# A change to a kernel

A Trainium2 kernel in raw Bass. Each change is traced through the code before it is run; then its result is given, and at the end why.

## The inputs

From the reference program:

~~~python
kernel_name = 'mk_flamingo_gated_d1_seqx_r8_f01f62'
~~~

The reference program's inputs, by name, type and shape:

~~~text
x: float32 [4, 256, 256]
fside_BxS2xS2_0: float32 [4, 256, 256]
ctx_1024: float32 [4, 256, 128]
g_xattn: float32 [1]
g_ffn: float32 [1]
L0_ffn_expert_wealth: float32 [8]
L0_ffn_conf_W: float32 [8, 256]
L0_ffn_conf_b: float32 [8]
L0_ffn_base_gate: float32 [256, 896]
L0_ffn_base_up: float32 [256, 896]
L0_ffn_base_down: float32 [896, 256]
L0_ffn_gate_A: float32 [8, 256, 64]
L0_ffn_gate_B: float32 [8, 64, 896]
L0_ffn_up_A: float32 [8, 256, 64]
L0_ffn_up_B: float32 [8, 64, 896]
L0_ffn_down_A: float32 [8, 896, 64]
L0_ffn_down_B: float32 [8, 64, 256]
~~~

## The kernel

This version passes the check below. Parts that the changes do not touch are left out, as marked.

~~~python
from contextlib import ExitStack
import concourse.bass as bass
from concourse import mybir
ALU = mybir.AluOpType
ACT = mybir.ActivationFunctionType
F32 = mybir.dt.float32
F32R = mybir.dt.float32r
I32 = mybir.dt.int32
U32 = mybir.dt.uint32
BF16 = mybir.dt.bfloat16
AX_X = mybir.AxisListType.X
P = 128
# ... lines 13 to 17 left out
GE = 2
def pair_tiles(pairs, groups):
    return (pairs + groups * (P - 1)) // P
def products_of(m):
    def split_product(outs, hi, lo, whi, wlo, first, last):
        n = len(outs)
        for i in range(n):
            m.matmul(outs[i], hi, whi[i], start=first, stop=False, skip_group_check=True)
        for i in range(n):
            m.matmul(outs[i], hi, wlo[i], start=False, stop=False, skip_group_check=True)
        for i in range(n):
            ins = m.matmul(outs[i], lo, whi[i], start=False, stop=last, skip_group_check=True)
        return ins
    return split_product
def build(nc, x, fside, ctxw, g_xattn, g_ffn, wealth, conf_W, conf_b,
          base_gate, base_up, base_down, gate_A, gate_B, up_A, up_B, down_A, down_B, xn, gun, yg, out):
    NB, S, H = x.shape
    I2 = ctxw.shape[2]
    E, _, R = gate_A.shape
    I = base_gate.shape[1]
    ER = E * R
    SCALING = 16.0 / 64.0
    TB = S // P
    NT = NB * TB
    HC, EC, IC = H // P, ER // P, I // P
    IH = I // 2
    K = 2
    NG = K * NT
    PAIRS = NG * P
    G = E // GE
    GR = GE * R
    PT = pair_tiles(PAIRS, G)
# ... lines 50 to 53 left out
    with stack:
        def sem(name):
            return stack.enter_context(nc.semaphore(name))
# ... lines 57 to 66 left out
        WdA_hi = sb("WdA_hi", [P, IC, G, GR], F32R)
        WdA_lo = sb("WdA_lo", [P, IC, G, GR], F32R)
# ... lines 69 to 78 left out
        pair_share = sb("pair_share", [P, PT])
# ... lines 80 to 85 left out
        with part1:
# ... lines 87 to 127 left out
            ptile = s1("ptile", [P, NG])
            prow = s1("prow", [P, NG])
# ... lines 130 to 138 left out
            attile = s1("attile", [P, NG, PT])
            attrib = s1("attrib", [P, NG, 4, PT], BF16)
# ... lines 141 to 144 left out
            best = s1("best", [P, 2, NT])
            key = s1("key", [P, NT])
            tiebreak = s1("tiebreak", [P, E])
            dif = s1("dif", [P, NT])
            part = s1("part", [P, 3, NG], BF16)
            rest = s1("rest", [P, 2, NG])
            quant = ExitStack()
            with quant:
                q1 = sb("q1", [P, NB, 4, H], F32, quant)
# ... lines 154 to 159 left out
            with quant:
                x2T_hi = sb("x2T_hi", [P, NB, 4, H], F32R, quant)[:, :, 2:4, :]
# ... lines 162 to 165 left out
            with quant:
                atrow = sb("atrow", [P, NG, P], BF16, quant)
        part2 = ExitStack()
        with part2:
            def s2(name, shape, dt=F32):
                return sb(name, shape, dt, part2)
            xin = s2("xin", [P, H])
            xT_hi = s2("xT_hi", [P, HC, P], F32R)
            xT_lo = s2("xT_lo", [P, HC, P], F32R)
            xa = s2("xa", [P, 2, GE, R])
            xaT_hi = s2("xaT_hi", [P, 2, P], F32R)
            xaT_lo = s2("xaT_lo", [P, 2, P], F32R)
            Wd_hi = s2("Wd_hi", [P, IC, H + GR], F32R)
            Wd_lo = s2("Wd_lo", [P, IC, H + GR], F32R)
            gb = s2("gb", [P, I])
            hbuf = s2("hbuf", [P, I])
            hT_hi = s2("hT_hi", [P, IC, P], F32R)
            hT_lo = s2("hT_lo", [P, IC, P], F32R)
            zb = s2("zb", [P, GE, R])
            zT_hi = s2("zT_hi", [P, P], F32R)
            zT_lo = s2("zT_lo", [P, P], F32R)
            yb = s2("yb", [P, 2, H])
# ... lines 188 to 195 left out
        with psum:
            pG = ps("pG", [P, 2, 512], F32, psum)
            pU = ps("pU", [P, 2, 512], F32, psum)
            pT = ps("pT", [P, 2, 512], F32, psum)
            pY = ps("pY", [P, 512], F32, psum)
# ... lines 201 to 222 left out
        s_conf, s_resid, s_wlo2 = sem("s_conf"), sem("s_resid"), sem("s_wlo2")
        s_logit, s_sig, s_dif, s_share = sem("s_logit"), sem("s_sig"), sem("s_dif"), sem("s_share")
        s_zero, s_warm, s_rounder = sem("s_zero"), sem("s_warm"), sem("s_rounder")
        s_before, s_onesb, s_iota = sem("s_before"), sem("s_onesb"), sem("s_iota")
# ... lines 227 to 233 stand in the diff
        s_xT, s_xhi, s_xlo = sem("s_xT"), sem("s_xhi"), sem("s_xlo")
        s_A, s_xac, s_xaT, s_xahi, s_xalo = sem("s_A"), sem("s_xac"), sem("s_xaT"), sem("s_xahi"), sem("s_xalo")
        s_g, s_u, s_silu, s_h = sem("s_g"), sem("s_u"), sem("s_silu"), sem("s_h")
        s_hT, s_hhi, s_hlo = sem("s_hT"), sem("s_hhi"), sem("s_hlo")
# ... lines 238 to 244 stand in the diff
        def add(moves, hi, lo, width):
            chunks.append((moves, hi, lo, width))
        def add_rows(source, hi, lo):
            for i in range(2):
                cols = slice(i * IH, (i + 1) * IH)
                add([(view(len(chunks))[:, 0:IH], source[:, cols])], hi[:, cols], lo[:, cols], IH)
# ... lines 251 to 253 left out
        for c in range(HC):
            for gu, w in enumerate((gate_A, up_A)):
                add([(view(len(chunks)).rearrange("p (e r) -> p e r", e=E), w[:, c * P:(c + 1) * P, :].rearrange("e h r -> h e r"))],
                    WA_hi[:, c, gu].rearrange("p g r -> p (g r)"), WA_lo[:, c, gu].rearrange("p g r -> p (g r)"), ER)
        CH_A = len(chunks)
        for gu, w in enumerate((gate_B, up_B)):
            for g in range(G):
                add_rows(w[GE * g:GE * (g + 1)].rearrange("e r i -> (e r) i"), WB_hi[:, gu, g, :], WB_lo[:, gu, g, :])
        CH_B = len(chunks)
        for c in range(IC):
            add([(view(len(chunks)).rearrange("p (e r) -> p e r", e=E), down_A[:, c * P:(c + 1) * P, :].rearrange("e i r -> i e r"))],
                WdA_hi[:, c].rearrange("p g r -> p (g r)"), WdA_lo[:, c].rearrange("p g r -> p (g r)"), ER)
        CH_DA = len(chunks)
        for g in range(0, G, 2):
            add([(view(len(chunks)).rearrange("p (g h) -> p g h", g=2), down_B[GE * g:GE * (g + 2)].rearrange("(g a) r h -> (a r) g h", a=GE))],
                WdB_hi[:, g:g + 2, :].rearrange("p g h -> p (g h)"), WdB_lo[:, g:g + 2, :].rearrange("p g h -> p (g h)"), 2 * H)
        CH_1 = len(chunks)
        for c0 in range(0, IC, 2):
            c1 = min(c0 + 2, IC)
            w = (c1 - c0) * H
            add([(view(len(chunks))[:, 0:w].rearrange("p (c h) -> p c h", h=H),
                  base_down[c0 * P:c1 * P, :].rearrange("(c p) h -> p c h", p=P))],
                Wd_hi[:, c0:c1, 0:H], Wd_lo[:, c0:c1, 0:H], w)
# ... lines 277 to 280 left out
        PRE = NT - 2
# ... lines 282 to 287 left out
        def _(sp):
            xv = x.rearrange("b (j p) h -> p (b j) h", p=P)
            for b in range(NB):
                sp.dma_start(xs_all[:, 2 * b:2 * b + 2, :], xv[:, 2 * b:2 * b + 2, :]).then_inc(d_x[b], 16)
            for b in range(NB):
                sp.wait_ge(d_x[b], 16)
            for n, (moves, _, _, _) in enumerate(chunks):
                if n >= RING:
                    sp.wait_ge(s_wlo, min(n - RING + 1, CH_1))
                for dst, src in moves:
                    sp.dma_start(dst, src).then_inc(d_raw[n % RING], 16)
            ov = out.rearrange("b (j p) h -> b p j h", p=P)
            for b in range(NB):
# ... lines 301 to 307 stand in the diff
            g.memset(ident[:, :], 0.0).then_inc(s_zero, 1)
            for i, value in enumerate((-0.5, 0.5)):
                g.memset(expo[:, i:i + 1], value).then_inc(s_expo, 1)
            for i, value in enumerate((ROUND, -ROUND)):
# ... lines 312 to 328 left out
            def split_lo(n):
                _, hi, lo, width = chunks[n]
                src = raw[:, n % RING, 0:width]
                if n >= CH_1:
                    src = src.rearrange("p (c h) -> p c h", h=H)
# ... lines 334 to 341 left out
            exponents = expo[:, :].unsqueeze(1).to_broadcast([P, HC, 2])
            def rstd_of(b):
                pool.wait_ge(s_var, b + 1)
                vs = mv[:, TB * b:TB * (b + 1), 1]
                g.tensor_scalar(vs, vs, LN_EPS, None, ALU.add).then_inc(s_eps, 1)
                pool.wait_ge(s_eps, b + 1)
                g.tensor_tensor(rstd[:, TB * b:TB * (b + 1)], vs, expo[:, 0:1].to_broadcast([P, TB]), ALU.pow).then_inc(s_rstd, 1)
            def roots(b):
                pool.wait_ge(s_ratio, b + 1)
                g.tensor_tensor(s_rs[:, b], ratio1[:, b, :].unsqueeze(2).to_broadcast([P, HC, 2]), exponents, ALU.pow).then_inc(s_srs, 1)
            def roots2(b):
                pool.wait_ge(s_ratio2, b + 1)
                g.tensor_tensor(s_rs2[:, b, :], ratio2[:, b:b + 1].to_broadcast([P, 2]), expo[:, :], ALU.pow).then_inc(s_srs2, 1)
            def rstd2_of(b):
                pool.wait_ge(s_var2, b + 1)
                vs = mv2[:, TB * b:TB * (b + 1), 1]
                g.tensor_scalar(vs, vs, LN_EPS, None, ALU.add).then_inc(s_eps2, 1)
                pool.wait_ge(s_eps2, b + 1)
                g.tensor_tensor(rstd2[:, TB * b:TB * (b + 1)], vs, expo[:, 0:1].to_broadcast([P, TB]), ALU.pow).then_inc(s_rstd2, 1)
# ... lines 361 to 387 left out
            def gather(j):
                if j:
                    pool.wait_ge(s_xT, j)
                g.indirect_dma_start(out=xin[:, :], out_offset=None, in_=xn,
                                     in_offset=bass.IndirectOffsetOnAxis(ap=tok[:, j:j + 1], axis=0)).then_inc(d_xin, 16)
            def gather_base(j):
                if j >= 3:
                    pool.wait_ge(s_gadd, j - 2)
                    pool.wait_ge(s_uadd, j - 2)
                g.indirect_dma_start(out=bin_[:, j % 2].rearrange("p a i -> p (a i)"), out_offset=None, in_=gun,
# ... lines 398 to 413 stand in the diff
            pool.wait_ge(s_share, 3)
            gather(0)
            gather(1)
            for i in range(3):
# ... lines 418 to 433 stand in the diff
            wv = fside.rearrange("b (j p) h -> p b j h", p=P)
            cv = ctxw.rearrange("b (j p) h -> p b j h", p=P)
            a.dma_start(gin[:, 0:1], g_xattn.rearrange("(a e) -> a e", a=1).to_broadcast([P, 1])).then_inc(d_gates, 16)
            a.dma_start(gin[:, 1:2], g_ffn.rearrange("(a e) -> a e", a=1).to_broadcast([P, 1])).then_inc(d_gates, 16)
            for b in range(NB):
                a.dma_start(q1[:, b, 2:4, :], wv[:, b]).then_inc(d_w[b], 16)
            def split(count, end=CH_1):
                for _ in range(count):
# ... lines 442 to 446 left out
                    if n >= CH_1:
                        src = src.rearrange("p (c h) -> p c h", h=H)
# ... lines 449 to 462 left out
            a.dma_start(rows[:, 0, :], conf_b.rearrange("(a e) -> a e", a=1).to_broadcast([P, E])).then_inc(d_small, 16)
            a.dma_start(rows[:, 1, :], wealth.rearrange("(a e) -> a e", a=1).to_broadcast([P, E])).then_inc(d_small, 16)
# ... lines 465 to 508 left out
            def unit_out(u):
                t, gu, i = unit_of(u)
                act.wait_ge(s_made, u + 1)
                k = u // 2
                if u == 0:
                    act.wait_ge(s_mm1, NB)
                if k >= 3 and i == 0:
                    act.wait_ge(d_bn[k % 3], 16 * (k // 3))
                a.copy(brow[:, k % 3, i * IH:(i + 1) * IH], unit_bank(u)[:, 0:IH]).then_inc(s_copied, 1)
                if i == 1:
                    act.wait_ge(s_copied, u + 1)
                    a.dma_start(gun[t * P:(t + 1) * P, gu * I:(gu + 1) * I], brow[:, k % 3, :]).then_inc(d_bn[k % 3], 16)
            def base_out(t):
                for u in range(4 * t, 4 * t + 4):
                    unit_out(u)
# ... lines 524 to 563 left out
            unit_out(0)
            split(1)
            unit_out(1)
            unit_out(2)
            scale2(3)
            unit_out(3)
            unit_out(4)
# ... lines 571 to 573 left out
            unit_out(5)
# ... lines 575 to 579 left out
            unit_out(6)
            unit_out(7)
            split(1)
            unit_out(8)
            split(1)
            unit_out(9)
            x2_hi(3)
            split(1)
            unit_out(10)
            resid(3)
            unit_out(11)
            split(3)
            act.wait_ge(s_logit, 1)
            a.activation(bids[:, :, :], bids[:, :, :], ACT.Sigmoid).then_inc(s_sig, 1)
            for u in range(12, 20):
                unit_out(u)
                split(1)
# ... lines 597 to 603 stand in the diff
            act.wait_ge(s_share, 3)
            def x_hi(j):
                act.wait_ge(s_xT, j + 1)
                if not (isinstance(j, int) and j == 0):
# ... lines 608 to 610 left out
                a.copy(xT_hi[:, :, :].rearrange("p c q -> p (c q)"), pX[:, 0:H]).then_inc(s_xhi, 1)
            def xa_hi(j, first=False):
                act.wait_ge(s_xaT, j + 1)
                if not first:
                    act.wait_ge(s_u, j)
                a.copy(xaT_hi[:, :, :].rearrange("p a q -> p (a q)"), pX[:, H:H + 2 * P]).then_inc(s_xahi, 1)
            def group(j):
                src = gid[0:1, j:j + 1] if isinstance(j, int) else gid[0:1, bass.ds(j, 1)]
                return act.value_load(src, min_val=0, max_val=G - 1)
            def down_A_group(j, i, g):
                if isinstance(j, int) and j == 0:
                    act.wait_ge(s_wlo, CH_DA)
                else:
                    act.wait_ge(s_down, j)
                to, w = ((Wd_hi, WdA_hi), (Wd_lo, WdA_lo))[i]
                a.copy(to[:, :, H:H + GR], w[:, :, bass.ds(g, 1), :].rearrange("p c a r -> p c (a r)")).then_inc(s_Wd, 1)
            def silu(j):
                act.wait_ge(s_gadd, j)
                a.activation(gb[:, :], gb[:, :], ACT.Silu).then_inc(s_silu, 1)
            def h_hi(j, first=False):
                act.wait_ge(s_hT, j + 1)
                if not first:
                    act.wait_ge(s_down, j)
                a.copy(hT_hi[:, :, :].rearrange("p c q -> p (c q)"),
                       pT[:, :, :].rearrange("p a q -> p (a q)")[:, 0:I]).then_inc(s_hhi, 1)
            def z_hi(j, first=False):
                act.wait_ge(s_zT, j + 1)
                if not first:
                    act.wait_ge(s_y, j)
                a.copy(zT_hi[:, :], pX[:, 0:P]).then_inc(s_zhi, 1)
            def tile(j, back2=True, back3=True, last=False):
                g = group(j - 1)
# ... lines 643 to 645 left out
                down_A_group(j - 1, 0, g)
                down_A_group(j - 1, 1, g)
                if not last:
                    x_hi(j + 1)
                silu(j)
# ... lines 651 to 657 stand in the diff
            x_hi(1)
            for i in range(3):
                act.wait_ge(d_bn[i], 16 * len(range(i, 2 * NT, 3)))
# ... lines 661 to 677 stand in the diff
            v = nc.vector
            chains = [0]
            s_chain = sem("s_chain")
            def link(ins):
# ... lines 682 to 692 left out
            def w_max(b):
                dve.wait_ge(s_wT, b + 1)
                v.tensor_reduce(amx[:, 1, b, :], A[4 + b][:, :].rearrange("p (c s) -> p c s", c=HC), AX_X, ALU.max,
# ... lines 696 to 699 left out
            def reciprocals(am, rc, low):
                link(v.tensor_scalar(rc, am, EPS, None, ALU.max))
                link(v.reciprocal(rc, rc))
                link(v.tensor_scalar(low, rc, EPS, EPS * EPS, ALU.mult, ALU.max))
            def x_norm(b):
                dve.wait_ge(s_rstd, b + 1)
                for t in range(TB * b, TB * (b + 1)):
                    v.tensor_scalar(q1[:, b, t % TB, :], xs_all[:, t, :], mv[:, t, 0:1], rstd[:, t:t + 1],
                                    ALU.subtract, ALU.mult).then_inc(s_xn, 1)
            def x_max(b):
                dve.wait_ge(s_xT1, b + 1)
                v.tensor_reduce(amx[:, 0, b, :], A[b][:, :].rearrange("p (c s) -> p c s", c=HC), AX_X, ALU.max,
                                apply_absolute_value=True).then_inc(s_xamax, 1)
            def quotient(b):
                dve.wait_ge(s_xamax, b + 1)
                for c in range(HC):
                    ins = v.tensor_scalar(ratio1[:, b, c:c + 1], amx[:, 0, b, c:c + 1], rc1[:, b, c:c + 1], low1[:, b, c:c + 1],
                                          ALU.mult, ALU.max)
                ins.then_inc(s_ratio, 1)
            def smooth(b):
# ... lines 720 to 722 left out
                for w in range(2):
                    qv = q1[:, b, 2 * w:2 * w + 2, :]
                    v.tensor_tensor(qv, qv, A[b][:, w * H:(w + 1) * H].unsqueeze(1).to_broadcast([P, 2, H]), ALU.mult).then_inc(s_smooth, 1)
                for w in range(2):
                    dve.wait_ge(s_smooth, 2 * b + 2)
                    v.tensor_reduce(A[b][:, 2 * w:2 * w + 2], q1[:, b, 2 * w:2 * w + 2, :], AX_X, ALU.max,
                                    apply_absolute_value=True).then_inc(s_am1, 1)
                dve.wait_ge(s_am1, 2 * b + 2)
                link(v.tensor_scalar(sc1[:, b, :], A[b][:, 0:4], EPS, 1.0 / QMAX, ALU.max, ALU.mult))
                v.reciprocal(inv1[:, b, :], sc1[:, b, :]).then_inc(s_inv1, 1)
            def deq1(b):
# ... lines 734 to 737 left out
                for j in range(TB):
                    ins = v.scalar_tensor_tensor(out=hq[:, b % 2, j, :], in0=A[b][:, j * S:(j + 1) * S],
                                                 scalar=sc1[:, b, j:j + 1], in1=rowb[:, 0, :], op0=ALU.mult, op1=ALU.mult)
                ins.then_inc(s_deq1, 1)
            def act_up(b):
                dve.wait_ge(s_sg, b + 1)
                v.tensor_tensor(q2[:, b, 0:2, :], A[4 + b][:, 0:2 * I2].rearrange("p (j q) -> p j q", j=TB), hq[:, b % 2, :, I2:2 * I2], ALU.mult).then_inc(s_a, 1)
            def c_max(b):
                dve.wait_ge(s_cT, b + 1)
                v.tensor_reduce(amx2[:, 1, b:b + 1], A[4 + b][:, 0:S], AX_X, ALU.max, apply_absolute_value=True).then_inc(s_camax, 1)
# ... lines 748 to 750 left out
            def a_max(b):
                dve.wait_ge(s_aT, b + 1)
                link(v.tensor_reduce(amx2[:, 0, b:b + 1], A[b][:, 0:S], AX_X, ALU.max, apply_absolute_value=True))
                v.tensor_scalar(ratio2[:, b:b + 1], amx2[:, 0, b:b + 1], rc2[:, b:b + 1], low2[:, b:b + 1],
                                ALU.mult, ALU.max).then_inc(s_ratio2, 1)
            def smooth2(b):
                dve.wait_ge(s_bc2, b + 1)
                dve.wait_ge(d_c[b], 16)
                link(v.tensor_tensor(q2[:, b].rearrange("p (w j) q -> p w j q", w=2), q2[:, b].rearrange("p (w j) q -> p w j q", w=2),
                                     A[b][:, 0:2 * I2].rearrange("p (w q) -> p w q", w=2).unsqueeze(2).to_broadcast([P, 2, 2, I2]),
                                     ALU.mult))
                link(v.tensor_reduce(A[b][:, 0:4], q2[:, b], AX_X, ALU.max, apply_absolute_value=True))
                link(v.tensor_scalar(sc2[:, b, :], A[b][:, 0:4], EPS, 1.0 / QMAX, ALU.max, ALU.mult))
                v.reciprocal(inv2[:, b, :], sc2[:, b, :]).then_inc(s_inv2, 1)
            def x1_rows(b):
                dve.wait_ge(s_mm2, b + 1)
                dve.wait_ge(s_crow, b + 1)
                for j in range(TB):
                    ins = v.scalar_tensor_tensor(out=A[b][:, j * H:(j + 1) * H], in0=A[b][:, j * H:(j + 1) * H],
                                                 scalar=sc2[:, b, j:j + 1], in1=rowb[:, 1, :], op0=ALU.mult, op1=ALU.mult)
# ... lines 771 to 773 left out
                v.tensor_tensor(xv_, xv_, xs_all[:, 2 * b:2 * b + 2, :], ALU.add).then_inc(s_x1, 1)
# ... lines 775 to 781 left out
            def x1_norm(b):
                dve.wait_ge(s_rstd2, b + 1)
                for t in range(TB * b, TB * (b + 1)):
                    v.tensor_scalar(q1[:, b, t % TB, :], A[b][:, t % TB * H:(t % TB + 1) * H], mv2[:, t, 0:1], rstd2[:, t:t + 1],
                                    ALU.subtract, ALU.mult).then_inc(s_x2, 1)
# ... lines 787 to 858 left out
            v.tensor_tensor(bids[:, :, :], A[1][:, 0:NT * E].rearrange("p (t e) -> p t e", t=NT), row(0), ALU.add).then_inc(s_logit, 1)
            dve.wait_ge(s_sig, 1)
            dve.wait_ge(s_tiebreak, E)
            tiebreak_b = tiebreak[:, :].unsqueeze(1).to_broadcast([P, NT, E])
            link(v.tensor_tensor(bids[:, :, :], bids[:, :, :], row(1), ALU.mult))
            for k in range(K):
                link(v.tensor_reduce(best[:, k, :], bids[:, :, :], AX_X, ALU.max))
                link(v.tensor_tensor(eq[:, :, :], bids[:, :, :], per_tile(best[:, k, :]), ALU.is_equal))
                link(v.tensor_tensor(eq[:, :, :], eq[:, :, :], tiebreak_b, ALU.mult))
                link(v.tensor_reduce(key[:, :], eq[:, :, :], AX_X, ALU.max))
                link(v.tensor_tensor(pick[:, k], tiebreak_b, per_tile(key[:, :]), ALU.is_equal))
                if k == 0:
                    link(v.scalar_tensor_tensor(out=bids[:, :, :], in0=pick[:, k], scalar=-BIG, in1=bids[:, :, :],
                                                op0=ALU.mult, op1=ALU.add))
                else:
                    v.tensor_tensor(dif[:, :], best[:, 0, :], best[:, 1, :], ALU.subtract).then_inc(s_dif, 1)
            pick_ = pick[:, :, :, :].rearrange("p k t (g a) -> p (k t) g a", a=GE)
            link(v.tensor_reduce(gp[:, :, :], pick_, AX_X, ALU.add))
            v.tensor_copy(pickb[:, :, :], gp[:, :, :]).then_inc(s_pickb, 1)
            v.tensor_reduce(par[:, :], pick_[:, :, :, 1], AX_X, ALU.add)
# ... lines 879 to 884 left out
            CNT = NG * G
            def floor_of(out_, in_, plus):
                link(v.tensor_scalar(out_, in_, 1.0 / P, plus - 0.5 + 0.5 / P, ALU.mult, ALU.add))
                link(v.tensor_scalar(out_, out_, ROUND, ROUND, ALU.add, ALU.subtract))
            floor_of(tiles_g[:, :], A[7][:, CNT:CNT + G], 1.0 - 1.0 / P)
            link(v.tensor_copy(csum[:, 0, G:2 * G], tiles_g[:, :]))
            for i, d in enumerate((1, 2)):
                link(v.tensor_tensor(csum[:, i + 1, G:2 * G], csum[:, i, G:2 * G], csum[:, i, G - d:2 * G - d], ALU.add))
            ends = csum[:, 2, G:2 * G]
            link(v.tensor_tensor(start_g[:, :], ends, tiles_g[:, :], ALU.subtract))
            link(v.scalar_tensor_tensor(out=place[:, :, :], in0=start_g[:, :].unsqueeze(1).to_broadcast([P, NG, G]), scalar=float(P),
                                        in1=A[7][:, 0:CNT].rearrange("p (g e) -> p g e", g=NG), op0=ALU.mult, op1=ALU.add))
            link(v.tensor_tensor(place[:, :, :], place[:, :, :], gp[:, :, :], ALU.mult))
            link(v.tensor_reduce(placef[:, :], place[:, :, :], AX_X, ALU.add))
            floor_of(ptile[:, :], placef[:, :], 0.0)
            link(v.scalar_tensor_tensor(out=prow[:, :], in0=ptile[:, :], scalar=-float(P), in1=placef[:, :], op0=ALU.mult, op1=ALU.add))
            dve.wait_ge(s_made, 8)
            dve.wait_ge(d_xn, 16 * NB)
            v.tensor_tensor(atrow[:, :, :], prow[:, :].unsqueeze(2).to_broadcast([P, NG, P]),
                            fcol[:, :].unsqueeze(1).to_broadcast([P, NG, P]), ALU.is_equal).then_inc(s_atrow, 1)
            link(v.tensor_tensor(attile[:, :, :], ptile[:, :].unsqueeze(2).to_broadcast([P, NG, PT]),
                                 fcol[:, 0:PT].unsqueeze(1).to_broadcast([P, NG, PT]), ALU.is_equal))
            v.tensor_tensor(attrib[:, :, 0, :], attile[:, :, :], fcol[:, 0:NG].unsqueeze(2).to_broadcast([P, NG, PT]), ALU.mult)
            v.tensor_scalar(attrib[:, :, 1, :], attile[:, :, :], frow[:, :], None, ALU.mult)
            v.tensor_tensor(attrib[:, :, 2, :], attile[:, :, :], par[:, :].unsqueeze(2).to_broadcast([P, NG, PT]), ALU.mult)
            v.tensor_copy(attrib[:, :, 3, :], attile[:, :, :]).then_inc(s_attrib, 1)
            link(v.tensor_tensor(past[:, :, :], fcol[0:1, 0:PT].unsqueeze(2).to_broadcast([1, PT, G]),
                                 ends[0:1].unsqueeze(1).to_broadcast([1, PT, G]), ALU.is_ge))
            link(v.tensor_reduce(gidf[:, :], past[:, :, :], AX_X, ALU.add))
# ... lines 914 to 917 left out
            v.tensor_scalar(mask[:, :, 1], sorted_[:, 2, :], SCALING, None, ALU.mult)
            v.tensor_scalar(mask[:, :, 0], sorted_[:, 2, :], -SCALING, SCALING, ALU.mult, ALU.add)
            link(v.scalar_tensor_tensor(out=destf[:, :], in0=sorted_[:, 0, :], scalar=float(P), in1=sorted_[:, 1, :],
                                        op0=ALU.mult, op1=ALU.add))
            link(v.tensor_tensor(sorted_[:, 3, :], sorted_[:, 3, :], fpad[:, :], ALU.mult))
            link(v.tensor_tensor(destf[:, :], destf[:, :], fpad[:, :], ALU.add))
            link(v.tensor_tensor(destf[:, :], destf[:, :], sorted_[:, 3, :], ALU.subtract))
            link(v.tensor_copy(dest[:, :], destf[:, :]))
            v.tensor_scalar(tok[:, :], dest[:, :], NT * P - 1, None, ALU.bitwise_and).then_inc(s_plan, 1)
            dve.wait_ge(s_share, 2)
            v.tensor_scalar(share[:, :, :], share[:, :, :], gates[:, 1:2], None, ALU.mult).then_inc(s_share, 1)
            v.tensor_scalar(dest1[:, :], dest[:, :], NT * P, None, ALU.bitwise_xor).then_inc(s_dest1, 1)
# ... lines 930 to 936 left out
            for i in range(3):
                ins = v.tensor_tensor(attrib[:, :, i, :], attile[:, :, :], part[:, i, :].unsqueeze(2).to_broadcast([P, NG, PT]), ALU.mult)
            ins.then_inc(s_parts, 1)
# ... lines 940 to 942 left out
            def x_lo(j):
                dve.wait_ge(s_xhi, j + 1)
                v.tensor_tensor(xT_lo[:, :, :].rearrange("p c q -> p (c q)"), pX[:, 0:H],
                                xT_hi[:, :, :].rearrange("p c q -> p (c q)"), ALU.subtract).then_inc(s_xlo, 1)
            def mask_of(j, a):
                m_ = mask[:, j, :] if isinstance(j, int) else mask[:, bass.ds(j, 1), :].rearrange("p a e -> p (a e)")
                if a == 1:
                    return m_.unsqueeze(2).to_broadcast([P, GE, R])
                return m_.unsqueeze(1).unsqueeze(3).to_broadcast([P, a, GE, R])
            def xa_mask(j, first=False):
                dve.wait_ge(s_A, j + 1)
                if not first:
# ... lines 955 to 965 stand in the diff
                v.tensor_tensor(xaT_lo[:, :, :].rearrange("p a q -> p (a q)"), pX[:, H:H + 2 * P],
                                xaT_hi[:, :, :].rearrange("p a q -> p (a q)"), ALU.subtract).then_inc(s_xalo, 1)
            def halves(ap):
                return ap.rearrange("p (a i) -> p a i", a=2)
            def g_add(j, slot):
                dve.wait_ge(s_g, j + 1)
                dve.wait_ge(d_bin[slot], 8 * j + (0, 8)[slot])
                dve.wait_ge(s_h, j)
                v.tensor_tensor(halves(gb[:, :]), pG[:, :, 0:IH], halves(bin_[:, slot, 0, :]), ALU.add).then_inc(s_gadd, 1)
            def u_add(j, slot):
                dve.wait_ge(s_u, j + 1)
                dve.wait_ge(s_hT, j)
                v.tensor_tensor(halves(hbuf[:, :]), pU[:, :, 0:IH], halves(bin_[:, slot, 1, :]), ALU.add).then_inc(s_uadd, 1)
            def h_mul(j):
                dve.wait_ge(s_silu, j + 1)
                dve.wait_ge(s_uadd, j)
                v.tensor_tensor(hbuf[:, :], hbuf[:, :], gb[:, :], ALU.mult).then_inc(s_h, 1)
            def h_lo(j):
                dve.wait_ge(s_hhi, j + 1)
                v.tensor_tensor(hT_lo[:, :, :].rearrange("p c q -> p (c q)"),
                                pT[:, :, :].rearrange("p a q -> p (a q)")[:, 0:I],
                                hT_hi[:, :, :].rearrange("p c q -> p (c q)"), ALU.subtract).then_inc(s_hlo, 1)
# ... lines 988 to 999 stand in the diff
                h_lo(j - 1)
                if back2:
                    y_copy(j - 2, slot, isinstance(j, int) and j <= 3)
                g_add(j, slot)
                if not last:
                    x_lo(j + 1)
                u_add(j, slot)
# ... lines 1007 to 1009 left out
                    xa_lo(j + 1)
                z_mask(j - 1, not back2)
            def late_lo(n):
                _, hi, lo, width = chunks[n]
# ... lines 1014 to 1021 stand in the diff
            x_lo(1)
            for i in range(3):
                dve.wait_ge(d_bn[i], 16 * len(range(i, 2 * NT, 3)))
            xa_mask(1)
            dve.wait_ge(s_u, 1)
            dve.wait_ge(s_silu, 1)
            v.tensor_tensor(halves(hbuf[:, :]), pU[:, :, 0:IH], halves(gb[:, :]), ALU.mult).then_inc(s_h, 1)
# ... lines 1029 to 1034 stand in the diff
            with dve.Fori(4, PT - 2, 2) as j:
# ... lines 1036 to 1047 stand in the diff
            pe.wait_ge(s_ident, 1)
            split_product = products_of(m)
            def w_T(b):
                pe.wait_ge(d_w[b], 16)
                for c in range(HC):
# ... lines 1053 to 1074 left out
            def along_rows(to, column, unit_rows):
                return m.matmul(to, column.to_broadcast([P, P]), unit_rows[:, :], start=True, stop=True)
# ... lines 1077 to 1125 left out
            def products2(b):
                pe.wait_ge(s_q2T, b + 1)
                for j in range(TB):
                    ins = m.matmul(A[b][:, j * H:(j + 1) * H], q2T[:, b % 2, 0, j * P:(j + 1) * P], q2T[:, b % 2, 1, :],
# ... lines 1130 to 1137 left out
            def logits(b):
# ... lines 1139 to 1141 left out
                for t in range(TB * b, TB * (b + 1)):
                    q = slice((t % TB) * P, (t % TB + 1) * P)
                    for c in range(HC):
                        ins = split_product([A[1][:, t * E:(t + 1) * E]], x2T_hi[:, b, c, q], x2T_lo[:, b, c, q],
# ... lines 1146 to 1153 left out
            def unit(u):
                t, gu, i = unit_of(u)
                b, q = t // TB, slice((t % TB) * P, (t % TB + 1) * P)
                if u == 0:
                    pe.wait_ge(s_resid, 1)
                if u >= 2:
                    pe.wait_ge(s_copied, u - 1)
                if u % 8 == 0:
                    pe.wait_ge(s_x2lo, b + 1)
                for c in range(HC):
                    if t == 0:
                        pe.wait_ge(s_wlo, 2 * (gu * HC + c) + i + 1)
                    ins = split_product([unit_bank(u)[:, 0:IH]], x2T_hi[:, b, c, q], x2T_lo[:, b, c, q],
                                        [Wbase_hi[:, gu, c, i * IH:(i + 1) * IH]], [Wbase_lo[:, gu, c, i * IH:(i + 1) * IH]],
                                        c == 0, c == HC - 1)
                ins.then_inc(s_made, 1)
            def base(t):
                for u in range(4 * t, 4 * t + 4):
                    unit(u)
# ... lines 1173 to 1218 left out
            unit(0)
            unit(1)
            factors2(3)
            unit(2)
            unit(3)
            unit(4)
# ... lines 1225 to 1227 left out
            unit(5)
# ... lines 1229 to 1233 left out
            unit(6)
            unit(7)
            unit(8)
            unit(9)
            x2_T(3)
            unit(10)
            unit(11)
            logits(3)
            for u in range(12, 17):
                unit(u)
# ... lines 1244 to 1246 left out
            CNT = NG * G
            pf = pickb[:, :, :].rearrange("p g e -> p (g e)")
            m.matmul(A[7][:, 0:CNT], beforeb[:, :], pf, start=True, stop=True)
            for d in range(1, NG):
                m.matmul(A[7][:, d * G:CNT], onesb[:, :], pf[:, 0:CNT - d * G], start=False, stop=True, skip_group_check=True)
            for g in range(NG):
                ins = m.matmul(A[7][:, CNT:CNT + G], onesb[:, :], pickb[:, g, :], start=False, stop=(g == NG - 1), skip_group_check=True)
            ins.then_inc(s_rank, 1)
            for u in range(17, 23):
                unit(u)
            pe.wait_ge(s_atrow, 1)
            pe.wait_ge(s_attrib, 1)
            for g in range(NG):
# ... lines 1260 to 1272 stand in the diff
                return pe.value_load(src, min_val=0, max_val=G - 1)
            def x_T(j):
                pe.wait_ge(d_xin, 16 * (j + 1))
                for c in range(HC):
                    ins = m.transpose(pX[:, c * P:(c + 1) * P], xin[:, c * P:(c + 1) * P], ident[:, :])
                ins.then_inc(s_xT, 1)
            def project_A(j, e):
                pe.wait_ge(s_xlo, j + 1)
                for c in range(HC):
                    wsl = [w[:, c, :, bass.ds(e, 1), :].rearrange("p a g r -> p a (g r)") for w in (WA_hi, WA_lo)]
                    ins = split_product([pX[:, H:2 * H].rearrange("p (a r) -> p a r", a=2)], xT_hi[:, c, :], xT_lo[:, c, :],
                                        [wsl[0]], [wsl[1]], c == 0, c == HC - 1)
                ins.then_inc(s_A, 1)
            def xa_T(j):
                pe.wait_ge(s_xac, j + 1)
                for gu in range(2):
                    ins = m.transpose(pX[:, H + gu * P:H + (gu + 1) * P], xa[:, gu].rearrange("p e r -> p (e r)"), ident[:, :])
                ins.then_inc(s_xaT, 1)
            def expand_B(j, gu, halves_, e, first=False):
                if halves_[0] == 0:
                    if gu == 0:
                        pe.wait_ge(s_xalo, j + 1)
                    if first:
                        pe.wait_ge(s_wlo, CH_B)
                    elif isinstance(j, int) and j == 1:
                        pe.wait_ge(s_h, 1)
                    else:
                        pe.wait_ge((s_gadd, s_uadd)[gu], j - 1)
                pp = (pG, pU)[gu]
                for i in halves_:
                    wsl = [w[:, gu, bass.ds(e, 1), i * IH:(i + 1) * IH].rearrange("p a w -> p (a w)") for w in (WB_hi, WB_lo)]
                    ins = split_product([pp[:, i, 0:IH]], xaT_hi[:, gu, :], xaT_lo[:, gu, :], [wsl[0]], [wsl[1]], not first, True)
                if i == 1:
                    ins.then_inc((s_g, s_u)[gu], 1)
            def h_T(j, first=False):
                pe.wait_ge(s_h, j + 1)
                if not first:
                    pe.wait_ge(s_hlo, j)
                for c in range(IC):
                    ins = m.transpose(pT[:, c // 4, (c % 4) * P:(c % 4 + 1) * P], hbuf[:, c * P:(c + 1) * P], ident[:, :])
                ins.then_inc(s_hT, 1)
            def down_products(j, chunks_, first=False):
                if chunks_[0] == 0:
                    pe.wait_ge(s_hlo, j + 1)
                    pe.wait_ge(s_Wd, 2 * (j + 1))
                    if first:
                        pe.wait_ge(s_wlo2, NCH - CH_1)
                    else:
                        pe.wait_ge(s_yc, j)
                        pe.wait_ge(s_zc, j)
                for c in chunks_:
                    ins = split_product([pY[:, 0:H + GR]], hT_hi[:, c, :], hT_lo[:, c, :],
                                        [Wd_hi[:, c, :]], [Wd_lo[:, c, :]], c == 0, c == IC - 1)
                if c == IC - 1:
                    ins.then_inc(s_down, 1)
# ... lines 1328 to 1337 stand in the diff
                if back2:
                    z_T(j - 2)
                expand_B(j, 0, (1,), e)
                expand_B(j, 1, (0,), e)
                if back2:
                    down_B_products(j - 2, group(j - 2))
# ... lines 1344 to 1346 left out
                down_products(j - 1, range(0, 3), not back2)
                if not last:
                    project_A(j + 1, group(j + 1))
                down_products(j - 1, range(3, IC - 1), not back2)
                if not last:
                    xa_T(j + 1)
# ... lines 1353 to 1359 stand in the diff
            for c in range(HC):
                base_product(1, c, xT_hi[:, c, :], xT_lo[:, c, :], False)
            xa_T(0)
            pe.wait_ge(s_copied, 4 * NT)
# ... lines 1364 to 1369 stand in the diff
            expand_B(0, 0, (0, 1), e, first=True)
            project_A(1, group(1))
            expand_B(0, 1, (0, 1), e, True)
            xa_T(1)
            h_T(0, True)
            tile(1, back2=False)
            tile(2)
            tile(3)
            with pe.Fori(4, PT - 2, 2) as j:
                tile(j)
# ... lines 1380 to 1389 stand in the diff
def kernel(**inputs):
    import numpy as _np
    import concourse.bacc as _bacc
    from concourse import mybir as _mybir
# ... lines 1394 to 1402 left out
    tiles = pair_tiles(pairs, inputs['L0_ffn_gate_A'].shape[0] // GE)
# ... lines 1404 to 1410 left out
~~~

## The check

Each version is built for the chip and then run in the instruction-level simulator with its race detector on. The run must end, and the outputs must be finite and agree with the reference within bounds. A version can fail by a data race, a semaphore race, a deadlock, NaN or inf, wrong values, a read of memory that it has not written, or a refusal by the build. The simulator fills memory that was never written with NaN and refuses most reads of bytes that still belong to an earlier tile. The race detector takes semaphore waits and drains, with what follows from them, as order. Queue order serves between TensorE's matmuls and transposes, except in the row-tile case below; on another engine it does not order a compute instruction's write after an earlier compute instruction's read, whatever the distance. It also counts as data races, when nothing orders them, two engines on one PSUM bank and 32-partition quadrant, reads included; two matmuls from different row tiles of one tiling mode into one bank and quadrant; and two Pool instructions in which different Q7 cores both read or both write the same 16 partitions, the cores being counted from each operand's start partition. A wait on an engine's compute instruction covers its earlier compute instructions. Most reads of SBUF or PSUM bytes last written under another tensor's name are refused, padding included.

## Change 1, to the kernel above

~~~diff
--- before.py
+++ after.py
@@ -227,7 +227,7 @@
         s_before0 = sem("s_before0")
         s_pickb, s_rank, s_atrow, s_attrib, s_sorted, s_plan = (sem("s_pickb"), sem("s_rank"), sem("s_atrow"), sem("s_attrib"),
                                                                sem("s_sorted"), sem("s_plan"))
-        d_xin, d_y = sem("d_xin"), sem("d_y")
+        d_xin, d_first = sem("d_xin"), sem("d_first")
         d_bin = [sem("d_bin0"), sem("d_bin1")]
         s_gadd, s_uadd = sem("s_gadd"), sem("s_uadd")
         s_direct = sem("s_direct")
@@ -238,7 +238,7 @@
         s_Wd = sem("s_Wd")
         s_down, s_zc, s_zT, s_zhi, s_zlo, s_y, s_yc = (sem("s_down"), sem("s_zc"), sem("s_zT"), sem("s_zhi"), sem("s_zlo"),
                                                        sem("s_y"), sem("s_yc"))
-        d_out, s_parts, s_pairs, s_dest1 = sem("d_out"), sem("s_parts"), sem("s_pairs"), sem("s_dest1")
+        d_out, s_parts, s_pairs, s_dest1, d_second = sem("d_out"), sem("s_parts"), sem("s_pairs"), sem("s_dest1"), sem("d_second")
         chunks = []
         def view(n):
             return raw[:, n % RING, :]
@@ -301,7 +301,8 @@
                 sp.wait_ge(s_resid, b + 1)
                 sp.dma_start(ov[b], xs_all[:, TB * b:TB * (b + 1), :]).then_inc(d_out, 16)
             sp.wait_ge(d_out, 16 * NB)
-            sp.wait_ge(d_y, 32 * PT)
+            sp.wait_ge(d_first, 16 * PT)
+            sp.wait_ge(d_second, 16 * PT)
         @block.gpsimd
         def _(pool):
             g = nc.gpsimd
@@ -398,16 +399,19 @@
                                      in_offset=bass.IndirectOffsetOnAxis(ap=tok[:, j:j + 1], axis=0)).then_inc(d_bin[j % 2], 16)
             rows_out = out.rearrange("b s h -> (b s) h")
             def add_to_tokens(j, k):
-                if k == 0:
+                second = k != j % 2
+                if not second:
                     pool.wait_ge(s_yc, j + 1)
-                if k or j:
-                    pool.wait_ge(d_y, 32 * j + 16 * k)
-                else:
+                if second:
+                    pool.wait_ge(d_first, 16 * (j + 1))
+                    if j:
+                        pool.wait_ge(d_second, 16 * j)
+                elif j == 0:
                     pool.wait_ge(d_out, 16 * NB)
                 index = (dest, dest1)[k]
                 g.indirect_dma_start(out=rows_out, out_offset=bass.IndirectOffsetOnAxis(ap=index[:, j:j + 1], axis=0),
                                      in_=yb[:, j % 2, :], in_offset=None, bounds_check=NB * S - 1, oob_is_err=False,
-                                     compute_op=ALU.add).then_inc(d_y, 16)
+                                     compute_op=ALU.add).then_inc(d_second if second else d_first, 16)
             pool.wait_ge(s_plan, 1)
             pool.wait_ge(s_dest1, 1)
             pool.wait_ge(d_xn, 16 * NB)
@@ -418,16 +422,17 @@
                 pool.wait_ge(d_bn[i], 16 * len(range(i, 2 * NT, 3)))
             pool.wait_ge(s_direct, 1)
             gather_base(1)
+            gather(2)
             gather_base(2)
             for j in range(1, PT + 4):
-                if 2 <= j < PT:
+                if 3 <= j < PT:
                     gather(j)
                 if 0 <= j - 4:
-                    add_to_tokens(j - 4, 1)
+                    add_to_tokens(j - 4, 1 - j % 2)
                 if 3 <= j < PT:
                     gather_base(j)
                 if 0 <= j - 3 < PT:
-                    add_to_tokens(j - 3, 0)
+                    add_to_tokens(j - 3, (j - 3) % 2)
         @block.scalar
         def _(act):
             a = nc.scalar
@@ -597,7 +602,7 @@
             act.wait_ge(s_dif, 1)
             a.activation(share[:, 0, :], dif[:, :], ACT.Sigmoid).then_inc(s_share, 1)
             a.activation(share[:, 1, :], dif[:, :], ACT.Sigmoid, scale=-1.0).then_inc(s_share, 1)
-            for u in range(20, 30):
+            for u in range(20, 4 * NT - 1):
                 unit_out(u)
             act.wait_ge(s_plan, 1)
             act.wait_ge(d_xn, 16 * NB)
@@ -651,7 +656,6 @@
                 if not last:
                     xa_hi(j + 1)
             x_hi(0)
-            unit_out(4 * NT - 2)
             unit_out(4 * NT - 1)
             xa_hi(0, first=True)
             a.activation(warm[:, :], gates[:, 0:1], ACT.Silu).then_inc(s_warm, 1)
@@ -661,17 +665,15 @@
             act.wait_ge(s_g, 1)
             a.activation(gb[:, :].rearrange("p (a i) -> p a i", a=2), pG[:, :, 0:IH], ACT.Silu).then_inc(s_silu, 1)
             xa_hi(1)
+            act.wait_ge(s_pairs, 1)
             split(NCH - CH_1, NCH)
             tile(1, back2=False)
             tile(2, back3=False)
             with act.Fori(3, PT - 1) as j:
                 tile(j)
             tile(PT - 1, last=True)
-            g = group(PT - 1)
             h_hi(PT - 1)
             z_hi(PT - 2)
-            down_A_group(PT - 1, 0, g)
-            down_A_group(PT - 1, 1, g)
             z_hi(PT - 1)
         @block.vector
         def _(dve):
@@ -955,11 +957,11 @@
                     dve.wait_ge(s_xaT, j)
                 v.tensor_tensor(xa[:, :, :, :], pX[:, H:2 * H].rearrange("p (a e r) -> p a e r", a=2, e=GE), mask_of(j, 2),
                                 ALU.mult).then_inc(s_xac, 1)
-            def z_mask(j, first=False):
+            def z_mask(j, first=False, source=pY[:, H:H + GR]):
                 dve.wait_ge(s_down, j + 1)
                 if not first:
                     dve.wait_ge(s_zT, j)
-                v.tensor_tensor(zb[:, :, :], pY[:, H:H + GR].rearrange("p (e r) -> p e r", e=GE), mask_of(j, 1),
+                v.tensor_tensor(zb[:, :, :], source.rearrange("p (e r) -> p e r", e=GE), mask_of(j, 1),
                                 ALU.mult).then_inc(s_zc, 1)
             def xa_lo(j):
                 dve.wait_ge(s_xahi, j + 1)
@@ -988,12 +990,13 @@
             def z_lo(j):
                 dve.wait_ge(s_zhi, j + 1)
                 v.tensor_tensor(zT_lo[:, :], pX[:, 0:P], zT_hi[:, :], ALU.subtract).then_inc(s_zlo, 1)
-            def y_copy(j, slot, early=False):
+            def y_copy(j, slot, early=False, source=pY[:, 0:H]):
                 dve.wait_ge(s_y, j + 1)
                 if not early:
-                    dve.wait_ge(d_y, 32 * j - 32)
+                    dve.wait_ge(d_first, 16 * j - 16)
+                    dve.wait_ge(d_second, 16 * j - 16)
                 column = pair_share[:, j:j + 1] if isinstance(j, int) else pair_share[:, bass.ds(j, 1)]
-                v.tensor_tensor(yb[:, slot, :], pY[:, 0:H], column.to_broadcast([P, H]), ALU.mult).then_inc(s_yc, 1)
+                v.tensor_tensor(yb[:, slot, :], source, column.to_broadcast([P, H]), ALU.mult).then_inc(s_yc, 1)
             def tile(j, slot, back2=True, back3=True, last=False):
                 if back2:
                     z_lo(j - 2)
@@ -1014,8 +1017,6 @@
                 dve.wait_ge(s_whi, n + 1)
                 v.tensor_tensor(lo, raw[:, n % RING, 0:width].rearrange("p (c h) -> p c h", h=H), hi, ALU.subtract).then_inc(s_wlo2, 1)
             dve.wait_ge(s_resid, NB)
-            dve.wait_ge(s_pairs, 1)
-            v.tensor_reduce(pair_share[:, :], A[5][:, 0:3 * PT].rearrange("p (a j) -> p j a", a=3), AX_X, ALU.add)
             x_lo(0)
             xa_mask(0, True)
             xa_lo(0)
@@ -1029,6 +1030,8 @@
             xa_lo(1)
             for n in range(CH_1, NCH):
                 late_lo(n)
+            dve.wait_ge(s_pairs, 1)
+            v.tensor_reduce(pair_share[:, :], pY[:, H + GR:H + GR + 3 * PT].rearrange("p (a j) -> p j a", a=3), AX_X, ALU.add)
             tile(1, 1, back2=False)
             tile(2, 0, back3=False)
             tile(3, 1)
@@ -1036,12 +1039,12 @@
                 tile(j, 0)
                 tile(j + 1, 1)
             tile(PT - 1, (PT - 1) % 2, last=True)
+            h_lo(PT - 1)
             z_lo(PT - 2)
-            h_lo(PT - 1)
+            z_mask(PT - 1, source=pU[:, 0, 0:GR])
             y_copy(PT - 2, PT % 2)
-            z_mask(PT - 1)
             z_lo(PT - 1)
-            y_copy(PT - 1, (PT - 1) % 2)
+            y_copy(PT - 1, (PT - 1) % 2, source=pG[:, 0, 0:H])
         @block.tensor
         def _(pe):
             m = nc.tensor
@@ -1260,13 +1263,8 @@
                 ins = m.matmul(A[6][:, 0:4 * PT], atrow[:, g, :], attrib[:, g].rearrange("p a j -> p (a j)"),
                                start=(g == 0), stop=(g == NG - 1))
             ins.then_inc(s_sorted, 1)
-            for u in range(23, 4 * NT - 2):
+            for u in range(23, 4 * NT - 1):
                 unit(u)
-            pe.wait_ge(s_parts, 1)
-            for g in range(NG):
-                ins = m.matmul(A[5][:, 0:3 * PT], atrow[:, g, :], attrib[:, g, 0:3].rearrange("p a j -> p (a j)"),
-                               start=(g == 0), stop=(g == NG - 1))
-            ins.then_inc(s_pairs, 1)
             pe.wait_ge(s_plan, 1)
             def group(j):
                 src = gid[0:1, j:j + 1] if isinstance(j, int) else gid[0:1, bass.ds(j, 1)]
@@ -1328,10 +1326,28 @@
             def z_T(j):
                 pe.wait_ge(s_zc, j + 1)
                 m.transpose(pX[:, 0:P], zb[:, :, :].rearrange("p e r -> p (e r)"), ident[:, :]).then_inc(s_zT, 1)
-            def down_B_products(j, e):
+            def last_down_A(e):
+                pe.wait_ge(s_uadd, PT - 1)
+                pe.wait_ge(s_hhi, PT)
+                wsl = [w[:, :, bass.ds(e, 1), :].rearrange("p c a r -> p c (a r)") for w in (WdA_hi, WdA_lo)]
+                for i in range(2):
+                    for c in range(IC):
+                        m.matmul(pU[:, 0, 0:GR], hT_hi[:, c, :], wsl[i][:, c, :], start=(i == 0 and c == 0), stop=False,
+                                 skip_group_check=True)
+                pe.wait_ge(s_hlo, PT)
+                for c in range(IC):
+                    ins = m.matmul(pU[:, 0, 0:GR], hT_lo[:, c, :], wsl[0][:, c, :], start=False, stop=(c == IC - 1),
+                                   skip_group_check=True)
+                ins.then_inc(s_down, 1)
+            def last_down():
+                pe.wait_ge(s_gadd, PT - 1)
+                for c in range(IC):
+                    split_product([pG[:, 0, 0:H]], hT_hi[:, c, :], hT_lo[:, c, :],
+                                  [Wd_hi[:, c, 0:H]], [Wd_lo[:, c, 0:H]], c == 0, c == IC - 1)
+            def down_B_products(j, e, to=pY[:, 0:H]):
                 pe.wait_ge(s_zlo, j + 1)
                 wsl = [w[:, bass.ds(e, 1), :].rearrange("p a w -> p (a w)") for w in (WdB_hi, WdB_lo)]
-                split_product([pY[:, 0:H]], zT_hi[:, :], zT_lo[:, :], [wsl[0]], [wsl[1]], False, True).then_inc(s_y, 1)
+                split_product([to], zT_hi[:, :], zT_lo[:, :], [wsl[0]], [wsl[1]], False, True).then_inc(s_y, 1)
             def tile(j, back2=True, last=False):
                 e = group(j)
                 expand_B(j, 0, (0,), e)
@@ -1353,7 +1369,6 @@
                 down_products(j - 1, range(IC - 1, IC), not back2)
                 h_T(j)
             x_T(0)
-            unit(4 * NT - 2)
             unit(4 * NT - 1)
             pe.wait_ge(s_wlo, CH_A)
             project_A(0, group(0))
@@ -1364,6 +1379,11 @@
             for c in range(HC):
                 ins = base_product(0, c, xT_hi[:, c, :], xT_lo[:, c, :], False)
             ins.then_inc(s_direct, 1)
+            pe.wait_ge(s_parts, 1)
+            for g in range(NG):
+                ins = m.matmul(pY[:, H + GR:H + GR + 3 * PT], atrow[:, g, :], attrib[:, g, 0:3].rearrange("p a j -> p (a j)"),
+                               start=(g == 0), stop=(g == NG - 1))
+            ins.then_inc(s_pairs, 1)
             pe.wait_ge(s_xalo, 1)
             x_T(1)
             e = group(0)
@@ -1380,10 +1400,11 @@
                 tile(j + 1)
             tile(PT - 1, last=True)
             z_T(PT - 2)
+            last_down_A(group(PT - 1))
             down_B_products(PT - 2, group(PT - 2))
-            down_products(PT - 1, range(IC))
+            last_down()
             z_T(PT - 1)
-            down_B_products(PT - 1, group(PT - 1))
+            down_B_products(PT - 1, group(PT - 1), pG[:, 0, 0:H])
 _INS = ['x', 'fside_BxS2xS2_0', 'ctx_1024', 'g_xattn', 'g_ffn', 'L0_ffn_expert_wealth', 'L0_ffn_conf_W', 'L0_ffn_conf_b',
         'L0_ffn_base_gate', 'L0_ffn_base_up', 'L0_ffn_base_down', 'L0_ffn_gate_A', 'L0_ffn_gate_B', 'L0_ffn_up_A',
         'L0_ffn_up_B', 'L0_ffn_down_A', 'L0_ffn_down_B']
~~~

### Trace

**Step 1. Hunks in order.**
- `d_y` becomes `d_first` and `d_second`; SP waits for `16 * PT` on each.
- Pool: `add_to_tokens` picks a semaphore by `second = k != j % 2`, and odd tiles swap `dest` and `dest1`. `gather(2)` moves before `gather_base(2)`.
- ACT: `unit_out(4*NT-2)` moves before the `s_plan` wait; `s_pairs` wait before the late `split`; the last `down_A_group` pair is removed.
- DVE: `z_mask` and `y_copy` take a `source`; `pair_share` reduce moves behind `late_lo` and reads `pY`; tail reordered.
- PE: unit 30 is earlier; the pairs matmul moves from `A[5]` to `pY[:, H+GR:]`, after `s_direct`; `last_down_A` writes `pU` bank 0, `last_down` writes `pG` bank 0; the last `down_B_products` goes to `pG`.

**Step 2. Sizes.** `csum` with shifts 1 and 2 fits G = 4, so E = 8. `pX[:, H:2*H]` holds two blocks of P, so H = 256 and GR = 128. NB = 4 and TB = 2 fit `x2_hi(3)`, so NT = 8, NG = 16, PT = (2048 + 508)//128 = 19. Pairs columns are 384 to 384+57 = 441, below 512: inside one bank.

**Step 3. Do the two adds meet the right order?** Pool trip j=3: first(0), k=0, waits `s_yc` 1 and `d_out` 64. Trip 4: second(0), k=1, waits `d_first` 16; then first(1), k=1, waits only `s_yc` 2. Trip 5: second(1), k=0, waits `d_first` 32 and `d_second` 16; first(2), k=0. Last trip j=22: second(18) waits `d_first` 304 and `d_second` 288. Each semaphore gets 19 increments of 16 = 304, as SP expects.

**Step 4. Can second(t-1) and first(t) collide in `out`?** They are in flight together. For accumulating DMAs the Trainium skill (DMA page) says a write that lands between the read and write of another on the same bytes is lost. Their k values: second(t-1) has k = 1-(t-1)%2 = t%2; first(t) has k = t%2. Equal. `dest` is in bounds only for first picks, `dest1 = dest ^ NT*P` only for second picks, and each token has exactly one of each over all tiles. So rows are disjoint; padding carries `fpad` and falls to `bounds_check`. (The value of `fpad` is left out; its use is unchanged.) first(t) against second(t-2): second(t-1) waited for `d_second` 16(t-1) before it was issued, and first(t) stands behind it on the queue. Ordered. What remains is whether the detector works on actual rows; no printed line says.

**Step 5. Semaphore ambiguity.** `y_copy(j)` waits 16j-16 on both. first(j-1) is issued only after second(j-2) saw `d_first` at 16(j-1), so partial increments cannot fill in for first(j-2). second(j-1) itself waits `d_second` 16(j-1). Neither value can be met by a mix. Slot `yb[j%2]` is thus free: j=2 waits 16 and 16, tile 0 complete.

**Step 6. `gather(2)` earlier.** It waits `s_xT` 2, from `x_T(1)`. PE reaches that after `s_direct`, `s_parts`, the pairs matmul and `s_xalo` 1, none of which needs `gather_base(1)` or `(2)`. `d_xin` stays unambiguous: gather(2) follows x_T(1), which waited 32. No cycle.

**Step 7. Unit 30.** PE units 23..30 then the plan wait; ACT `range(20, 31)` gives 20..30, then 31 after `x_hi(0)`. unit(30) waits `s_copied` 29, within ACT's reach. Counts reach 32 before `pe.wait_ge(s_copied, 4*NT)`. Its bank expression is left out, but the pairs product no longer comes in between.

**Step 8. Pairs in `pY`.** Earlier `A[6]`-style readers ended before `s_plan` and `s_parts`; both are waited on by PE. start=(g==0) clears the bank's bits, later g accumulate. The next PE write to `pY` is `down_products(0)`, which waits `s_hlo` 1. On DVE the `pair_share` reduce precedes `tile(1)`, hence `h_lo(0)`: a wait on that instruction covers the reduce. Bank conflict closed, and pair_share is visible to `y_copy(0)` since `s_y` follows from `s_hlo`.

**Step 9. Do part-2 tensors overwrite `atrow` or `attrib` before the later matmul reads them?** `Wd_hi` now waits `s_pairs`; `late_lo` waits `s_whi` from that split. `gb` waits `s_g`, which PE increments after pairs; `hbuf`, `hT`, `zb` follow. Written before pairs: `xin`, `xT_*`, `xa`, `xaT_*`, the first 6 KiB of part 2, and `bin_`, after only `s_direct`. `atrow` is at the quantised region's base, behind all of part 1, whose early sizes are left out, as is `bin_`'s place. No overlap can be shown from the printed lines. `xT_hi` no longer follows `s_parts` either; again only a layout in omitted lines could make that matter. What follows xa comes behind the parts on DVE through `s_xac`.

**Step 10. PE tail.** After tile(18), counts are `s_down` 18, `s_zT` 17. z_T(17) waits `s_zc` 18. `last_down_A` waits `s_uadd` 18: u_add(1..18) makes 18, so `pU` has been read. It waits `s_hhi` 19, then `s_hlo` 19. Terms are hi·whi, hi·wlo, lo·whi, all three. WdA reads are behind `s_Wd`, whose ACT copies waited `s_wlo` CH_DA. It raises `s_down` to 19. `last_down` waits `s_gadd` 18, so pG has been read; Wd columns 0:H are never rewritten. The removed `s_yc` and `s_zc` waits protected `pY`, which it no longer writes.

**Step 11. Deadlock in the tail?** ACT h_hi(18): `s_hT` 19 and `s_down` 18, both from tile(18). z_hi(17): `s_zT` 18, `s_y` 17. DVE h_lo(18) then z_lo(17) then z_mask(18) on `s_down` 19, which needs h_hi and h_lo. PE down_B(17) needs `s_zlo` 18, available. z_T(18) waits `s_zc` 19, which covers z_lo(17)'s read of `pX`; z_hi(18) waits `s_y` 18, so `zT_hi` is free. y_copy(17) reads `pY` while PE writes `pG`; z_mask(18) reads `pU` bank 0 after its last write. down_B(18) accumulates on pG bits set by last_down. y_copy(18) waits `s_y` 19. Slots: 17→`PT % 2` = 1, 18→0. The chain ends.

**Step 12. Legality.** PSUM sources are one per DVE op, with SBUF operands beside. Dynamic slice `wsl[i][:, c, :]` is a static index after a one-wide `ds`; the same slices are used on ACT. Moving width 256 or 128, inside a bank.

**Step 13. Weighing.** No printed line gives a fault. The riskiest new access is first(t) beside second(t-1) on `out`, closed by `add_to_tokens(j - 4, 1 - j % 2)` and `(j - 3) % 2` giving equal k and disjoint rows; next comes part-2 reuse under `atrow`, closed for Wd by `act.wait_ge(s_pairs, 1)`. The forecast is a pass, with a data race as the residual risk.

Verdict before the run: it passes the check (chance of passing: 71 in 100).

### Result

The version passed the check. It also gave the right result on a Trainium2 chip.

## Why change 1 passed

A near version failed with a semaphore race:

~~~text
SemaphoreRace: DVE (I-3658) waits for semaphore $201 d_y >= 32, which can be met by Pool (I-346) (incremented it to 32) and also by Pool (I-346) (incremented it to 32), Pool (I-355) (incremented it to 48), Pool (I-363) (incremented it to 64): on hardware the wait may pass after either.
~~~

From that version to this one (the hunks that bear on the fault; 3 others are left out):

~~~diff
--- before.py
+++ after.py
@@ -403,5 +404,7 @@
                     pool.wait_ge(s_yc, j + 1)
                 if second:
-                    pool.wait_ge(d_y, 32 * j + 16)
+                    pool.wait_ge(d_first, 16 * (j + 1))
+                    if j:
+                        pool.wait_ge(d_second, 16 * j)
                 elif j == 0:
                     pool.wait_ge(d_out, 16 * NB)
@@ -409,5 +412,5 @@
                 g.indirect_dma_start(out=rows_out, out_offset=bass.IndirectOffsetOnAxis(ap=index[:, j:j + 1], axis=0),
                                      in_=yb[:, j % 2, :], in_offset=None, bounds_check=NB * S - 1, oob_is_err=False,
-                                     compute_op=ALU.add).then_inc(d_y, 16)
+                                     compute_op=ALU.add).then_inc(d_second if second else d_first, 16)
             pool.wait_ge(s_plan, 1)
             pool.wait_ge(s_dest1, 1)
@@ -991,5 +994,6 @@
                 dve.wait_ge(s_y, j + 1)
                 if not early:
-                    dve.wait_ge(d_y, 32 * j - 32)
+                    dve.wait_ge(d_first, 16 * j - 16)
+                    dve.wait_ge(d_second, 16 * j - 16)
                 column = pair_share[:, j:j + 1] if isinstance(j, int) else pair_share[:, bass.ds(j, 1)]
                 v.tensor_tensor(yb[:, slot, :], source, column.to_broadcast([P, H]), ALU.mult).then_inc(s_yc, 1)
~~~

The easiest place to break was the DVE wait before `yb` is overwritten. Pool issues the first add of tile t while the second add of tile t-1 may still be in flight, because the first one waits for no add.

In the near version both counted on `d_y`. `y_copy(2)` waited `32 * j - 32` = 32, meant as both adds of tile 0. After the first add's 16, the other 16 could come from the second add of tile 0 or from the first add of tile 1. The message names DVE (I-3658) with Pool I-346, I-355 and I-363; which add each id is remains likely only.

Here the increment goes to `d_second if second else d_first`. Each second add waits `d_first, 16 * (j + 1)` and `d_second, 16 * j`, so each semaphore has at most one add in flight. `y_copy(2)` waits 16 on each, and only tile 0's adds can meet them.

The deciding rule is in the message and in the Trainium skill's DMA page: two DMAs in flight on one semaphore can fill each other's count. Before the change every later add waited `32 * j + 16 * k`, so no two overlapped.

The overlapping adds also need disjoint rows: swapping `dest` and `dest1` on odd tiles gives both the same k.

The trace in hindsight. The forecast was right. Step 5 decided it, with step 4 for the rows of `out`. Recounted: PT = 2556 // 128 = 19; the last second add waits 304 and 288, and each semaphore ends at 304; the pairs columns end at 441; unit 30 waits `s_copied` 29; `s_down` ends at 19.

Step 2 inferred its shapes. The `fpad` values in step 4, the bank expression in step 7 and the part 2 layout in step 9 rested on left-out lines. The pass shows that the checker reported no race for the overlapped adds or the reuse under `atrow` in this run; the chip run gave the right result.

To carry over. When serialised DMAs on one semaphore are allowed to overlap, check for each wait whether the later DMA's increments could fill the earlier one's count; with accumulating DMAs into one tensor, check also that the rows in flight together are disjoint.
